# A change to a kernel

A Trainium2 kernel in Tile for eight cores. Each change is traced through the code before it is run; then its result is given, and at the end why.

## The inputs

From the reference program:

~~~python
kernel_name = 'mk_flamingo_gated_d2_seqx_r4_c39691'
~~~

The reference program's inputs, by name, type and shape, before any split over the cores:

~~~text
x: bfloat16 [2, 512, 1024]
ctx_4096: bfloat16 [2, 1024, 1024]
g_xattn: bfloat16 [2]
g_ffn: bfloat16 [2]
L0_xattn_x1_scale: bfloat16 [1]
L0_xattn_x1_zp: bfloat16 [1]
L0_xattn_x2_scale: bfloat16 [1]
L0_xattn_x2_zp: bfloat16 [1]
L0_ffn_W_org: bfloat16 [1024, 1024]
L0_ffn_lora_down: bfloat16 [8, 1024, 64]
L0_ffn_lora_up: bfloat16 [8, 64, 1024]
L0_ffn_lora_keys: bfloat16 [8, 128]
L0_ffn_Wq: bfloat16 [128, 1024]
L1_xattn_Wq: bfloat16 [1024, 1024]
L1_xattn_Wk: bfloat16 [1024, 256]
L1_xattn_Wv: bfloat16 [1024, 256]
L1_xattn_Wo: bfloat16 [1024, 1024]
L1_ffn_gate_w: bfloat16 [1025, 3]
L1_ffn_gate_b: bfloat16 [3]
L1_ffn_w1: bfloat16 [3, 1024, 1024]
L1_ffn_b1: bfloat16 [3, 1024]
L1_ffn_w2: bfloat16 [3, 1024, 1024]
L1_ffn_b2: bfloat16 [3, 1024]
~~~

## The kernel

This version passes the check below.

~~~python
import math
import numpy as np
import concourse.bass as bass
import concourse.tile as tile
from concourse import mybir
F32 = mybir.dt.float32
BF = mybir.dt.bfloat16
U8 = mybir.dt.uint8
AF = mybir.ActivationFunctionType
ALU = mybir.AluOpType
AX = mybir.AxisListType
PSUM = bass.MemoryType.PSUM
GROUPS = [list(range(8))]
D = 1024
KT = 8
HD = 32
def input_shard_spec():
    return {
        "x": ("core_a", ("core_b", "hbm"), None),
        "ctx_4096": ("core_a", None, None),
        "L0_ffn_W_org": (("core_a", "core_b", "hbm"), None),
    }
def kernel(tc, ins, outs):
    nc = tc.nc
    out = outs[0]
    S, V, A, P, T = nc.sync, nc.vector, nc.scalar, nc.gpsimd, nc.tensor
    ident_np = np.eye(128, dtype=np.float32)
    vt = np.zeros((8, 128, 2), np.float32)
    bm = np.zeros((8, 128, 16), np.float32)
    for r in range(8):
        row = (r % 4) * 128 + np.arange(128)
        vl = int(512 * 0.3)
        vt[r, :, 0] = (row < vl) / (vl * 1024.0)
        vt[r, :, 1] = (row >= vl) / ((512 - vl) * 1024.0)
        for R in range(8):
            bm[r, :, R] = float(R // 4 == r // 4)
            bm[r, :, 8 + R] = float(R == 4 * (r // 4))
    ident_d = nc.inline_tensor(ident_np, name="ident_np")
    vt_d = nc.inline_tensor(vt.reshape(8 * 128, 2), name="vt_np")
    bm_d = nc.inline_tensor(bm.reshape(8 * 128, 16), name="bm_np")
    import contextlib
    with contextlib.ExitStack() as es:
        wp = es.enter_context(tc.tile_pool(name="wp", bufs=6))
        cp = es.enter_context(tc.tile_pool(name="cp", bufs=1))
        xp = es.enter_context(tc.tile_pool(name="xp", bufs=2))
        sp = es.enter_context(tc.tile_pool(name="sp", bufs=4))
        p2 = es.enter_context(tc.tile_pool(name="p2", bufs=3, space=PSUM))
        p1 = es.enter_context(tc.tile_pool(name="p1", bufs=2, space=PSUM))
        pid = nc.sync.partition_id()
        pidg = nc.gpsimd.partition_id()
        x_bf = cp.tile([128, D], BF, name="x_bf")
        S.dma_start(out=x_bf[:], in_=ins["x"][0])
        craw = wp.tile([128, KT, D], BF, name="craw", tag="w")
        cv = ins["ctx_4096"][0].rearrange("(k p) n -> p k n", p=128)
        sc_bf = cp.tile([128, 8], BF, name="sc_bf")
        for i, (nm, w) in enumerate(
            (("g_xattn", 2), ("g_ffn", 2), ("L0_xattn_x1_scale", 1), ("L0_xattn_x1_zp", 1),
             ("L0_xattn_x2_scale", 1), ("L0_xattn_x2_zp", 1))
        ):
            c0 = i * 2 if i < 2 else i + 2
            A.dma_start(out=sc_bf[:, c0:c0 + w], in_=ins[nm][None, :].to_broadcast([128, w]))
        for k in range(0, KT, 2):
            S.dma_start(out=craw[:, k:k + 2, :], in_=cv[:, k:k + 2, :])
        wo_raw = cp.tile([128, D], BF, name="wo_raw")
        S.dma_start(out=wo_raw[:], in_=ins["L0_ffn_W_org"][:, :])
        ident = cp.tile([128, 128], BF, name="ident")
        P.dma_start(out=ident[:], in_=ident_d[:, :])
        vtm = cp.tile([128, 2], F32, name="vtm")
        P.dma_start(out=vtm[:], in_=vt_d[bass.ds(pidg * 128, 128), :])
        bmm = cp.tile([128, 16], F32, name="bmm")
        P.dma_start(out=bmm[:], in_=bm_d[bass.ds(pidg * 128, 128), :])
        cown = cp.tile([128, 2, D], BF, name="cown")
        S.dma_start(
            out=cown[:],
            in_=ins["ctx_4096"][0, bass.ds((pid % 4) * 256, 256), :].rearrange("(k p) n -> p k n", p=128),
        )
        wkv = cp.tile([128, 2, KT, 256], BF, name="wkv")
        S.dma_start(out=wkv[:, 0], in_=ins["L1_xattn_Wk"].rearrange("(k p) n -> p k n", p=128))
        S.dma_start(out=wkv[:, 1], in_=ins["L1_xattn_Wv"].rearrange("(k p) n -> p k n", p=128))
        lwq = cp.tile([128, D], BF, name="lwq")
        S.dma_start(out=lwq[:], in_=ins["L0_ffn_Wq"][:, :])
        lkeys = cp.tile([8, 128], BF, name="lkeys")
        A.dma_start(out=lkeys[:], in_=ins["L0_ffn_lora_keys"][:, :])
        lora = wp.tile([128, 2, KT, 512], BF, name="lora", tag="w")
        ldv = ins["L0_ffn_lora_down"].rearrange("e (k p) r -> p k e r", p=128)
        for k in range(KT):
            S.dma_start(
                out=lora[:, 0, k, :].rearrange("p (e r) -> p e r", e=8), in_=ldv[:, k]
            )
        lup = lora[:, 1].rearrange("p k n -> p (k n)").rearrange("p (j n) -> p j n", j=4)
        S.dma_start(
            out=lup, in_=ins["L0_ffn_lora_up"].rearrange("e r n -> (e r) n").rearrange("(j p) n -> p j n", p=128)
        )
        gw_bf = cp.tile([128, KT, 3], BF, name="gw_bf")
        A.dma_start(out=gw_bf[:], in_=ins["L1_ffn_gate_w"][0:D, :].rearrange("(k p) n -> p k n", p=128))
        gwl = cp.tile([128, 6], BF, name="gwl")
        A.dma_start(out=gwl[:, 0:3], in_=ins["L1_ffn_gate_w"][D:D + 1, :].to_broadcast([128, 3]))
        A.dma_start(out=gwl[:, 3:6], in_=ins["L1_ffn_gate_b"][None, :].to_broadcast([128, 3]))
        b1T = cp.tile([128, 3, KT], BF, name="b1T")
        for e in range(3):
            A.dma_start(out=b1T[:, e, :], in_=ins["L1_ffn_b1"][e].rearrange("(k p) -> p k", p=128))
        b2 = cp.tile([1, 3, D], BF, name="b2")
        A.dma_start(out=b2[:], in_=ins["L1_ffn_b2"][None, :, :])
        def load_w(name, ap):
            t = wp.tile([128, KT, D], BF, name=name, tag="w")
            S.dma_start(out=t[:], in_=ap)
            return t
        sc = cp.tile([128, 8], F32, name="sc")
        V.tensor_copy(sc[:], sc_bf[:])
        rs = cp.tile([128, 2], F32, name="rs")
        V.reciprocal(rs[:, 0:1], sc[:, 4:5])
        V.reciprocal(rs[:, 1:2], sc[:, 6:7])
        tg = cp.tile([128, 4], F32, name="tg")
        A.activation(tg[:], sc[:, 0:4], AF.Tanh)
        c1 = cp.tile([128, 1], F32, name="c1")
        V.tensor_scalar(c1[:], tg[:, 0:1], sc[:, 4:5], sc[:, 6:7], ALU.mult, ALU.mult)
        nhalf = cp.tile([128, 1], F32, name="nhalf")
        V.memset(nhalf[:], -0.5)
        ones_bf = cp.tile([128, 128], BF, name="ones_bf")
        V.memset(ones_bf[:], 1.0)
        ones_f = cp.tile([1, 128], F32, name="ones_f")
        V.memset(ones_f[:], 1.0)
        def stats(xt):
            st = sp.tile([128, 2, 6], F32, name="st")
            for i in range(2):
                V.bn_stats(st[:, i, :], xt[:, i * 512:(i + 1) * 512])
            mv = sp.tile([128, 2], F32, name="mv")
            V.bn_aggr(mv[:], st[:])
            ve = sp.tile([128, 1], F32, name="ve")
            V.tensor_scalar(ve[:], mv[:, 1:2], 1e-5, None, ALU.add)
            rstd = sp.tile([128, 1], F32, name="rstd")
            P.tensor_tensor(rstd[:], ve[:], nhalf[:], ALU.pow)
            nmr = sp.tile([128, 1], F32, name="nmr")
            V.tensor_scalar(nmr[:], mv[:, 0:1], rstd[:], -1.0, ALU.mult, ALU.mult)
            return mv, rstd, nmr
        def transpose_to(dst, src_bf, sub=None):
            pt = p1.tile([128, KT, 128], BF, name="pt", tag="b1")
            for k in range(KT):
                T.transpose(pt[:, k, :], src_bf[:, k * 128:(k + 1) * 128], ident[:])
            if sub is None:
                V.tensor_copy(dst[:, 0:4, :], pt[:, 0:4, :])
                A.copy(dst[:, 4:8, :], pt[:, 4:8, :])
            else:
                V.tensor_scalar(dst[:], pt[:], sub, None, ALU.subtract)
        def norm_T(xt, name):
            mv, rstd, nmr = stats(xt)
            h = xp.tile([128, D], BF, name="h")
            V.tensor_scalar(h[:], xt[:], rstd[:], nmr[:], ALU.mult, ALU.add)
            hT = xp.tile([128, KT, 128], BF, name="hT")
            transpose_to(hT, h)
            return hT, rstd, nmr
        _, rstd, nmr = stats(x_bf)
        qa = sp.tile([128, 2], F32, name="qa")
        V.tensor_scalar(qa[:, 0:1], rstd[:], rs[:, 0:1], None, ALU.mult)
        V.tensor_scalar(qa[:, 1:2], nmr[:], rs[:, 0:1], sc[:, 5:6], ALU.mult, ALU.add)
        q1u = cp.tile([128, D], U8, name="q1u")
        V.tensor_scalar(q1u[:], x_bf[:], qa[:, 0:1], qa[:, 1:2], ALU.mult, ALU.add)
        q1b = cp.tile([128, D], BF, name="q1b")
        V.tensor_scalar(q1b[:], q1u[:], sc[:, 5:6], None, ALU.subtract)
        q1T = xp.tile([128, KT, 128], BF, name="hT")
        transpose_to(q1T, q1b)
        q2 = wp.tile([128, KT, D], BF, name="q2", tag="w")
        q2u = cp.tile([128, KT, D], U8, name="q2u")
        for k in range(KT):
            eng = (A, P)[k % 2]
            if eng is A:
                A.activation(q2u[:, k, :], craw[:, k, :], AF.Identity, scale=rs[:, 1:2], bias=sc[:, 7:8])
            else:
                P.tensor_scalar(q2u[:, k, :], craw[:, k, :], rs[:, 1:2], sc[:, 7:8], ALU.mult, ALU.add)
            V.tensor_scalar(q2[:, k, :], q2u[:, k, :], sc[:, 7:8], None, ALU.subtract)
        def gemm(ps, hT, w, first=True, last=True, wsel=None):
            for n in range(2):
                for k in range(KT):
                    T.matmul(ps[:, n * 512:(n + 1) * 512], lhsT=hT[:, k, :], rhs=w(k, n),
                             start=first and k == 0, stop=last and k == KT - 1)
        ps_a = p2.tile([128, D], F32, name="ps_a", tag="b2")
        gemm(ps_a, q1T, lambda k, n: q2[:, k, n * 512:(n + 1) * 512])
        x1 = xp.tile([128, D], F32, name="xres")
        for n in range(2):
            s = slice(n * 512, (n + 1) * 512)
            V.scalar_tensor_tensor(x1[:, s], ps_a[:, s], c1[:], x_bf[:, s], ALU.mult, ALU.add)
        wT = cp.tile([128, KT, 128], BF, name="wT")
        transpose_to(wT, wo_raw)
        wTall = wp.tile([128, 8, KT * 128], BF, name="wTall", tag="w")
        with tc.collective(replica_groups=GROUPS, shared_outs=[wTall[:]], sems=1, stream="w") as cc:
            inc = cc.remote_dma_broadcast_einops(
                wTall[:], wT[:].rearrange("p k n -> p (k n)"), remote_sem=cc.sems[0], repeat="R p f -> S p R f")
            cc.wait_inc(cc.sems[0], inc, acquire=[wTall[:]])
        wTv = wTall[:].rearrange("p r (k o) -> p r k o", k=KT)
        cT = cp.tile([128, KT, 256], BF, name="cT")
        for t in range(2):
            pt = p1.tile([128, KT, 128], BF, name="pt", tag="b1")
            for k in range(KT):
                T.transpose(pt[:, k, :], cown[:, t, k * 128:(k + 1) * 128], ident[:])
            A.copy(cT[:, :, t * 128:(t + 1) * 128], pt[:])
        kvo = cp.tile([128, 1024], BF, name="kvo")
        ps_kv = p2.tile([128, 1024], F32, name="ps_kv", tag="b2")
        for g in range(2):
            for k in range(KT):
                T.matmul(ps_kv[:, g * 256:(g + 1) * 256], lhsT=wkv[:, 0, k, g * 128:(g + 1) * 128],
                         rhs=cT[:, k, :], start=k == 0, stop=k == KT - 1)
        for t in range(2):
            for k in range(KT):
                T.matmul(ps_kv[:, 512 + t * 256:512 + (t + 1) * 256], lhsT=cT[:, k, t * 128:(t + 1) * 128],
                         rhs=wkv[:, 1, k, :], start=k == 0, stop=k == KT - 1)
        A.copy(kvo[:], ps_kv[:])
        kvall = wp.tile([128, 8, 1024], BF, name="kvall", tag="w")
        with tc.collective(replica_groups=GROUPS, shared_outs=[kvall[:]], sems=1, stream="kv") as cc:
            inc = cc.remote_dma_broadcast_einops(
                kvall[:], kvo[:], remote_sem=cc.sems[0], repeat="R p f -> S p R f")
            cc.wait_inc(cc.sems[0], inc, acquire=[kvall[:]])
        kvs = cp.tile([128, 4, 1024], BF, name="kvs")
        S.dma_start(out=kvs[:], in_=kvall[:, bass.ds((pid // 4) * 4, 4), :])
        def KTap(g, row0, k0, kn):
            v = kvs[row0:row0 + 32, :, g * 256:(g + 1) * 256]
            r0 = k0 // 256
            if kn >= 256:
                return v[:, r0:r0 + kn // 256, :]
            return v[:, r0, k0 % 256:k0 % 256 + kn]
        def Vap(kt, kv):
            return kvs[:, kt // 2, 512 + (kt % 2) * 256 + kv * 32:512 + (kt % 2) * 256 + kv * 32 + 32]
        pk = p1.tile([128, 64], F32, name="pk", tag="b1")
        pkb = pk[:].bitcast(BF)
        T.transpose(pkb[:, 0:8], lkeys[:], ident[0:8, 0:8])
        kT = cp.tile([128, 8], BF, name="kT")
        V.tensor_copy(kT[:], pkb[:, 0:8])
        pg = p1.tile([128, KT, 8], F32, name="pg", tag="b1")
        for k in range(KT):
            T.matmul(pg[:, k, :], lhsT=lwq[:, k * 128:(k + 1) * 128], rhs=kT[:], start=True, stop=True)
        Gm = cp.tile([128, KT, 8], BF, name="Gm")
        V.tensor_scalar(Gm[:], pg[:], 1.0 / (512.0 * math.sqrt(128.0)), None, ALU.mult)
        h1T, _, _ = norm_T(x1, "h1")
        pr = p1.tile([8, 128], F32, name="pr", tag="b1")
        for k in range(KT):
            T.matmul(pr[:], lhsT=Gm[:, k, :], rhs=h1T[:, k, :], start=k == 0, stop=k == KT - 1)
        pl = cp.tile([8, 1], F32, name="pl")
        V.reduce_sum(pl[:], pr[:], axis=AX.X)
        plall = cp.tile([8, 8, 1], F32, name="plall")
        with tc.collective(replica_groups=GROUPS, shared_outs=[plall[:]], sems=1, stream="s") as cc:
            inc = cc.remote_dma_broadcast_einops(
                plall[:], pl[:], remote_sem=cc.sems[0], repeat="R p f -> S p R f")
            cc.wait_inc(cc.sems[0], inc, acquire=[plall[:]])
        ps_b = p2.tile([128, D], F32, name="ps_b", tag="b2")
        gemm(ps_b, h1T, lambda k, n: wTv[:, 4 * n:4 * n + 4, k, :], last=False)
        pd = p1.tile([128, 4, 128], F32, name="pd", tag="b1")
        for j in range(4):
            for k in range(KT):
                T.matmul(pd[:, j, :], lhsT=lora[:, 0, k, j * 128:(j + 1) * 128], rhs=h1T[:, k, :],
                         start=k == 0, stop=k == KT - 1)
        lg = sp.tile([8, 8], F32, name="lg")
        V.tensor_tensor(lg[:], plall[:, :, 0], bmm[0:8, 0:8], ALU.mult)
        ls = sp.tile([8, 1], F32, name="ls")
        V.reduce_sum(ls[:], lg[:], axis=AX.X)
        identf = cp.tile([8, 8], F32, name="identf")
        V.tensor_copy(identf[:], ident[0:8, 0:8])
        lsb = sp.tile([8, 128], F32, name="lsb")
        V.tensor_copy(lsb[:], ls[:].to_broadcast([8, 128]))
        pc = p1.tile([128, 8], F32, name="pc", tag="b1")
        T.matmul(pc[:], lhsT=lsb[:], rhs=identf[:], start=True, stop=True)
        nmx = sp.tile([128, 1], F32, name="nmx")
        V.tensor_reduce(nmx[:], pc[:], AX.X, ALU.max, negate=True)
        ce = sp.tile([128, 8], F32, name="ce")
        cs = sp.tile([128, 1], F32, name="cs")
        A.activation(ce[:], pc[:], AF.Exp, bias=nmx[:], accum_out=cs[:])
        cr = sp.tile([128, 1], F32, name="cr")
        V.reciprocal(cr[:], cs[:])
        cf = sp.tile([128, 4], F32, name="cf")
        for hh in range(2):
            q = slice(64 * hh, 64 * hh + 64)
            V.tensor_scalar(cf[q, :], ce[q, hh:8:2], cr[q, :], None, ALU.mult)
        hlT = cp.tile([128, 4, 128], BF, name="hlT")
        for j in range(4):
            V.tensor_scalar(hlT[:, j, :], pd[:, j, :], cf[:, j:j + 1], None, ALU.mult)
        for n in range(2):
            for j in range(4):
                T.matmul(ps_b[:, n * 512:(n + 1) * 512], lhsT=hlT[:, j, :], rhs=lup[:, j, n * 512:(n + 1) * 512],
                         start=False, stop=j == 3)
        x2 = xp.tile([128, D], F32, name="xres")
        for n in range(2):
            s = slice(n * 512, (n + 1) * 512)
            V.scalar_tensor_tensor(x2[:, s], ps_b[:, s], tg[:, 2:3], x1[:, s], ALU.mult, ALU.add)
        wq = load_w("wq", ins["L1_xattn_Wq"].rearrange("(k p) n -> p k n", p=128))
        wqp = wp.tile([128, KT, D], BF, name="wqp", tag="w")
        for k in range(KT):
            for g in range(2):
                P.tensor_copy(
                    wqp[:, k, g * 512:(g + 1) * 512].rearrange("p (j l d) -> p j l d", j=4, l=4),
                    wq[:, k, g * 512:(g + 1) * 512].rearrange("p (l j d) -> p j l d", j=4, l=4),
                )
        wo = wp.tile([128, KT, D], BF, name="wo", tag="w")
        wov = ins["L1_xattn_Wo"].rearrange("(g l j d) n -> g j l d n", g=2, l=4, j=4)
        for g in range(2):
            for l in range(4):
                S.dma_start(out=wo[32 * l:32 * l + 32, 4 * g:4 * g + 4, :],
                            in_=wov[g, :, l].rearrange("j d n -> d j n"))
        w1 = [load_w(f"w1_{e}", ins["L1_ffn_w1"][e].rearrange("(k p) n -> p k n", p=128)) for e in range(3)]
        w2 = [load_w(f"w2_{e}", ins["L1_ffn_w2"][e].rearrange("(k p) n -> p k n", p=128)) for e in range(3)]
        h2T, _, _ = norm_T(x2, "h2")
        QT = cp.tile([128, 2, 4, 128], BF, name="QT")
        for g in range(2):
            pq = p1.tile([128, 4, 128], F32, name="pq", tag="b1")
            for j in range(4):
                for k in range(KT):
                    T.matmul(pq[:, j, :], lhsT=wqp[:, k, g * 512 + j * 128:g * 512 + (j + 1) * 128], rhs=h2T[:, k, :], start=k == 0, stop=k == KT - 1)
            A.activation(QT[:, g], pq[:], AF.Copy, scale=HD ** -0.5)
        O = cp.tile([128, 2, 4, 4, HD], BF, name="O")
        ap_ = es.enter_context(tc.tile_pool(name="attn", bufs=2))
        for g in range(2):
            for j in range(4):
                for l in range(4):
                    r = slice(32 * l, 32 * l + 32)
                    psS = p2.tile([128, D], F32, name="psS", tag="b2")
                    for n in range(2):
                        T.matmul(psS[:, n * 512:(n + 1) * 512], lhsT=QT[r, g, j, :],
                                 rhs=KTap(g, 32 * l, n * 512, 512), start=True, stop=True)
                    nm = sp.tile([128, 1], F32, name="nm")
                    V.tensor_reduce(nm[:], psS[:], AX.X, ALU.max, negate=True)
                    Pm = ap_.tile([128, D], BF, name="Pm")
                    sm = sp.tile([128, 1], F32, name="sm")
                    A.activation(Pm[:], psS[:], AF.Exp, bias=nm[:], accum_out=sm[:])
                    rm = sp.tile([128, 1], F32, name="rm")
                    V.reciprocal(rm[:], sm[:])
                    PT = ap_.tile([128, KT, 128], BF, name="PT")
                    transpose_to(PT, Pm)
                    po = p1.tile([128, HD], F32, name="po", tag="b1")
                    for k in range(KT):
                        T.matmul(po[:], lhsT=PT[:, k, :], rhs=Vap(k, 4 * g + l), start=k == 0, stop=k == KT - 1)
                    V.tensor_scalar(O[:, g, j, l, :], po[:], rm[:], None, ALU.mult)
        OT = xp.tile([128, KT, 128], BF, name="hT")
        transpose_to(OT, O[:].rearrange("p g j l d -> p (g j l d)"))
        ps_o = p2.tile([128, D], F32, name="ps_o", tag="b2")
        gemm(ps_o, OT, lambda k, n: wo[:, k, n * 512:(n + 1) * 512])
        x3 = xp.tile([128, D], F32, name="xres")
        for n in range(2):
            s = slice(n * 512, (n + 1) * 512)
            V.scalar_tensor_tensor(x3[:, s], ps_o[:, s], tg[:, 1:2], x2[:, s], ALU.mult, ALU.add)
        h3T, rstd, nmr = norm_T(x3, "h3")
        junk = cp.tile([128, D], BF, name="junk")
        rsum = sp.tile([128, 1], F32, name="rsum")
        A.activation(junk[:], x3[:], AF.Abs, scale=rstd[:], bias=nmr[:], accum_out=rsum[:])
        pgl = p1.tile([128, 3], F32, name="pgl", tag="b1")
        for k in range(KT):
            T.matmul(pgl[:], lhsT=h3T[:, k, :], rhs=gw_bf[:, k, :], start=k == 0, stop=k == KT - 1)
        gwlf = cp.tile([128, 6], F32, name="gwlf")
        V.tensor_copy(gwlf[:], gwl[:])
        glg = sp.tile([128, 3], F32, name="glg")
        V.tensor_tensor(glg[:], pgl[:], gwlf[:, 3:6], ALU.add)
        pst = p1.tile([1, 2], F32, name="pst", tag="b1")
        T.matmul(pst[:], lhsT=rsum[:], rhs=vtm[:], start=True, stop=True)
        pay = cp.tile([8, 8], F32, name="pay")
        V.memset(pay[:], 0.0)
        V.tensor_copy(pay[0:1, 0:2], pst[:])
        V.tensor_copy(pay[0:1, 2:5], glg[0:1, :])
        gall = cp.tile([8, 8, 8], F32, name="gall")
        with tc.collective(replica_groups=GROUPS, shared_outs=[gall[:]], sems=1, stream="s") as cc:
            inc = cc.remote_dma_broadcast_einops(
                gall[:], pay[:], remote_sem=cc.sems[0], repeat="R p f -> S p R f")
            cc.wait_inc(cc.sems[0], inc, acquire=[gall[:]])
        acts = []
        for e, fn in ((0, AF.Tanh), (1, AF.Gelu), (2, AF.Silu)):
            pp_ = p2.tile([128, KT, 128], F32, name="pp_", tag="b2")
            b1f = sp.tile([128, KT], F32, name="b1f")
            V.tensor_copy(b1f[:], b1T[:, e, :])
            aT = cp.tile([128, KT, 128], BF, name=f"aT{e}")
            for f in range(KT):
                for k in range(KT):
                    T.matmul(pp_[:, f, :], lhsT=w1[e][:, k, f * 128:(f + 1) * 128], rhs=h3T[:, k, :],
                             start=k == 0, stop=k == KT - 1)
                A.activation(aT[:, f, :], pp_[:, f, :], fn, bias=b1f[:, f:f + 1])
            acts.append(aT)
        pgb = p1.tile([128, 64], F32, name="pgb", tag="b1")
        T.matmul(pgb[:], lhsT=ones_f[:], rhs=gall[0:1].rearrange("p r f -> p (r f)"), start=True, stop=True)
        gb = sp.tile([128, 8, 8], F32, name="gb")
        V.tensor_copy(gb[:], pgb[:].rearrange("p (r f) -> p r f", r=8))
        vts = sp.tile([128, 5], F32, name="vts")
        tmpg = sp.tile([128, 8], F32, name="tmpg")
        for f in range(5):
            m0 = 0 if f < 2 else 8
            V.tensor_tensor(tmpg[:], gb[:, :, f], bmm[:, m0:m0 + 8], ALU.mult)
            V.reduce_sum(vts[:, f:f + 1], tmpg[:], axis=AX.X)
        rat = sp.tile([128, 1], F32, name="rat")
        V.tensor_scalar(rat[:], vts[:, 0:1], 1e-8, None, ALU.add)
        V.reciprocal(rat[:], rat[:])
        V.tensor_tensor(rat[:], rat[:], vts[:, 1:2], ALU.mult)
        LG = sp.tile([128, 2, 3], F32, name="LG")
        V.scalar_tensor_tensor(LG[:, 0, :], gwlf[:, 0:3], rat[:], glg[:], ALU.mult, ALU.add)
        V.scalar_tensor_tensor(LG[:, 1, :], gwlf[:, 0:3], rat[:], vts[:, 2:5], ALU.mult, ALU.add)
        mx = sp.tile([128, 1], F32, name="mx")
        V.tensor_reduce(mx[:], LG[:, 0, :], AX.X, ALU.max)
        nmx2 = sp.tile([128, 1], F32, name="nmx2")
        V.tensor_scalar(nmx2[:], mx[:], -1.0, None, ALU.mult)
        gs = sp.tile([128, 3], F32, name="gs")
        gsum = sp.tile([128, 1], F32, name="gsum")
        A.activation(gs[:], LG[:, 0, :], AF.Exp, bias=nmx2[:], accum_out=gsum[:])
        gr = sp.tile([128, 1], F32, name="gr")
        V.reciprocal(gr[:], gsum[:])
        V.tensor_scalar(gs[:], gs[:], gr[:], None, ALU.mult)
        v1 = sp.tile([128, 1], F32, name="v1")
        V.tensor_reduce(v1[:], gs[:], AX.X, ALU.max)
        t1 = sp.tile([128, 4], F32, name="t1")
        V.tensor_tensor(t1[:, 0:1], gs[:, 0:1], gs[:, 1:2], ALU.min)
        V.tensor_tensor(t1[:, 1:2], gs[:, 0:1], gs[:, 1:2], ALU.max)
        V.tensor_tensor(t1[:, 2:3], t1[:, 1:2], gs[:, 2:3], ALU.min)
        V.tensor_tensor(t1[:, 3:4], t1[:, 0:1], t1[:, 2:3], ALU.max)
        den = sp.tile([128, 1], F32, name="den")
        V.scalar_tensor_tensor(den[:], v1[:], 1e-8, t1[:, 3:4], ALU.add, ALU.add)
        V.reciprocal(den[:], den[:])
        V.tensor_tensor(den[:], den[:], tg[:, 3:4], ALU.mult)
        wv = sp.tile([128, 2], F32, name="wv")
        V.tensor_tensor(wv[:, 0:1], v1[:], den[:], ALU.mult)
        V.tensor_tensor(wv[:, 1:2], t1[:, 3:4], den[:], ALU.mult)
        gt = sp.tile([128, 3], F32, name="gt")
        V.tensor_tensor(gt[:, 0:1], LG[:, 1, 0:1], LG[:, 1, 1:2], ALU.is_ge)
        V.tensor_tensor(gt[:, 1:2], LG[:, 1, 0:1], LG[:, 1, 2:3], ALU.is_ge)
        V.tensor_tensor(gt[:, 2:3], LG[:, 1, 1:2], LG[:, 1, 2:3], ALU.is_ge)
        rk = sp.tile([128, 3], F32, name="rk")
        V.scalar_tensor_tensor(rk[:, 0:1], gt[:, 0:1], -1.0, gt[:, 1:2], ALU.mult, ALU.subtract)
        V.tensor_scalar(rk[:, 0:1], rk[:, 0:1], 2.0, None, ALU.add)
        V.scalar_tensor_tensor(rk[:, 1:2], gt[:, 0:1], 1.0, gt[:, 2:3], ALU.add, ALU.subtract)
        V.tensor_tensor(rk[:, 2:3], gt[:, 1:2], gt[:, 2:3], ALU.add)
        cgt = sp.tile([128, 2, 3], F32, name="cgt")
        V.tensor_scalar(cgt[:, 0, :], rk[:], 0.0, wv[:, 0:1], ALU.is_equal, ALU.mult)
        V.tensor_scalar(cgt[:, 1, :], rk[:], 1.0, wv[:, 1:2], ALU.is_equal, ALU.mult)
        cg = sp.tile([128, 3], F32, name="cg")
        V.tensor_tensor(cg[:], cgt[:, 0, :], cgt[:, 1, :], ALU.add)
        acc = x3
        ofin = cp.tile([128, D], BF, name="ofin")
        for e in range(3):
            pe = p2.tile([128, D], F32, name="pe", tag="b2")
            for n in range(2):
                s = slice(n * 512, (n + 1) * 512)
                T.matmul(pe[:, s], lhsT=ones_bf[0:1, :], rhs=b2[:, e, s], start=True, stop=False)
                for k in range(KT):
                    T.matmul(pe[:, s], lhsT=acts[e][:, k, :], rhs=w2[e][:, k, s], start=False, stop=k == KT - 1)
            dst = ofin if e == 2 else xp.tile([128, D], F32, name="xres")
            for n in range(2):
                s = slice(n * 512, (n + 1) * 512)
                V.scalar_tensor_tensor(dst[:, s], pe[:, s], cg[:, e:e + 1], acc[:, s], ALU.mult, ALU.add)
            acc = dst
        oall = wp.tile([128, 8, D], BF, name="oall", tag="w")
        with tc.collective(replica_groups=GROUPS, shared_outs=[oall[:]], sems=1, stream="o") as cc:
            inc = cc.remote_dma_broadcast_einops(
                oall[:], ofin[:], remote_sem=cc.sems[0], repeat="R p f -> S p R f")
            cc.wait_inc(cc.sems[0], inc, acquire=[oall[:]])
        S.dma_start(out=out.rearrange("b (r p) n -> p (b r) n", p=128), in_=oall[:])
~~~

## The check

Each version is built for the chip and then run in the instruction-level simulator with its race detector on. The run must end, and the outputs must be finite and agree with the reference within bounds. A version can fail by a data race, a semaphore race, a deadlock, NaN or inf, wrong values, a read of memory that it has not written, or a refusal by the build. The simulator fills memory that was never written with NaN and refuses most reads of bytes that still belong to an earlier tile. Tile gives a tile its slot at its first write; tiles of one tag take their slots in the order in which the code first writes them, while other ready work may be reordered; a deadlock over slots is found when the kernel is built.

## Change 1, to the kernel above

~~~diff
--- before.py
+++ after.py
@@ -3,6 +3,9 @@
 import concourse.bass as bass
 import concourse.tile as tile
 from concourse import mybir
+from concourse.libnrt import PhysicalAddress
+from concourse.kernels.custom_comms import subchip_allgather
+from concourse.kernels.custom_comms.operand import DstId, remote_transfer
 F32 = mybir.dt.float32
 BF = mybir.dt.bfloat16
 U8 = mybir.dt.uint8
@@ -11,6 +14,7 @@
 AX = mybir.AxisListType
 PSUM = bass.MemoryType.PSUM
 GROUPS = [list(range(8))]
+N_ARMS = subchip_allgather.NODE * (1 if subchip_allgather.plan(4, 0) == subchip_allgather.plan(4, 1) else 4)
 D = 1024
 KT = 8
 HD = 32
@@ -40,7 +44,7 @@
     bm_d = nc.inline_tensor(bm.reshape(8 * 128, 16), name="bm_np")
     import contextlib
     with contextlib.ExitStack() as es:
-        wp = es.enter_context(tc.tile_pool(name="wp", bufs=6))
+        wp = es.enter_context(tc.tile_pool(name="wp", bufs=7))
         cp = es.enter_context(tc.tile_pool(name="cp", bufs=1))
         xp = es.enter_context(tc.tile_pool(name="xp", bufs=2))
         sp = es.enter_context(tc.tile_pool(name="sp", bufs=4))
@@ -61,7 +65,9 @@
             A.dma_start(out=sc_bf[:, c0:c0 + w], in_=ins[nm][None, :].to_broadcast([128, w]))
         for k in range(0, KT, 2):
             S.dma_start(out=craw[:, k:k + 2, :], in_=cv[:, k:k + 2, :])
-        wo_raw = cp.tile([128, D], BF, name="wo_raw")
+        early = wp.tile([128, 8 * D], BF, name="early", tag="w")
+        early2 = wp.tile([128, 8 * D], BF, name="early2", tag="w")
+        wo_raw = early2[:, 4096:5120]
         S.dma_start(out=wo_raw[:], in_=ins["L0_ffn_W_org"][:, :])
         ident = cp.tile([128, 128], BF, name="ident")
         P.dma_start(out=ident[:], in_=ident_d[:, :])
@@ -69,15 +75,15 @@
         P.dma_start(out=vtm[:], in_=vt_d[bass.ds(pidg * 128, 128), :])
         bmm = cp.tile([128, 16], F32, name="bmm")
         P.dma_start(out=bmm[:], in_=bm_d[bass.ds(pidg * 128, 128), :])
-        cown = cp.tile([128, 2, D], BF, name="cown")
+        cown = early[:, 0:2048].rearrange("p (a n) -> p a n", a=2)
         S.dma_start(
             out=cown[:],
             in_=ins["ctx_4096"][0, bass.ds((pid % 4) * 256, 256), :].rearrange("(k p) n -> p k n", p=128),
         )
-        wkv = cp.tile([128, 2, KT, 256], BF, name="wkv")
+        wkv = early[:, 2048:6144].rearrange("p (a k n) -> p a k n", a=2, k=KT)
         S.dma_start(out=wkv[:, 0], in_=ins["L1_xattn_Wk"].rearrange("(k p) n -> p k n", p=128))
         S.dma_start(out=wkv[:, 1], in_=ins["L1_xattn_Wv"].rearrange("(k p) n -> p k n", p=128))
-        lwq = cp.tile([128, D], BF, name="lwq")
+        lwq = early2[:, 6144:7168]
         S.dma_start(out=lwq[:], in_=ins["L0_ffn_Wq"][:, :])
         lkeys = cp.tile([8, 128], BF, name="lkeys")
         A.dma_start(out=lkeys[:], in_=ins["L0_ffn_lora_keys"][:, :])
@@ -120,6 +126,14 @@
         V.memset(ones_bf[:], 1.0)
         ones_f = cp.tile([1, 128], F32, name="ones_f")
         V.memset(ones_f[:], 1.0)
+        K2 = [cp.tile([128, D], BF, name=f"K2_{u}") for u in range(4)]
+        V2 = cp.tile([128, KT, 8, 64], BF, name="V2")
+        m4z = [cp.tile([128, 4, 128], BF, name=f"m4z{u}") for u in range(4)]
+        for u in range(4):
+            P.memset(K2[u][32:64, :], 1.0)
+            P.memset(K2[u][96:128, :], 1.0)
+            P.memset(m4z[u][:], 0.0)
+        P.memset(V2[:], 1.0)
         def stats(xt):
             st = sp.tile([128, 2, 6], F32, name="st")
             for i in range(2):
@@ -160,7 +174,7 @@
         q1T = xp.tile([128, KT, 128], BF, name="hT")
         transpose_to(q1T, q1b)
         q2 = wp.tile([128, KT, D], BF, name="q2", tag="w")
-        q2u = cp.tile([128, KT, D], U8, name="q2u")
+        q2u = early2[:, 0:4096].bitcast(U8).rearrange("p (k n) -> p k n", k=KT)
         for k in range(KT):
             eng = (A, P)[k % 2]
             if eng is A:
@@ -179,21 +193,21 @@
         for n in range(2):
             s = slice(n * 512, (n + 1) * 512)
             V.scalar_tensor_tensor(x1[:, s], ps_a[:, s], c1[:], x_bf[:, s], ALU.mult, ALU.add)
-        wT = cp.tile([128, KT, 128], BF, name="wT")
+        wT = early2[:, 5120:6144].rearrange("p (k n) -> p k n", k=KT)
         transpose_to(wT, wo_raw)
         wTall = wp.tile([128, 8, KT * 128], BF, name="wTall", tag="w")
         with tc.collective(replica_groups=GROUPS, shared_outs=[wTall[:]], sems=1, stream="w") as cc:
             inc = cc.remote_dma_broadcast_einops(
-                wTall[:], wT[:].rearrange("p k n -> p (k n)"), remote_sem=cc.sems[0], repeat="R p f -> S p R f")
+                wTall[:], early2[:, 5120:6144], remote_sem=cc.sems[0], repeat="R p f -> S p R f")
             cc.wait_inc(cc.sems[0], inc, acquire=[wTall[:]])
         wTv = wTall[:].rearrange("p r (k o) -> p r k o", k=KT)
-        cT = cp.tile([128, KT, 256], BF, name="cT")
+        cT = early[:, 6144:8192].rearrange("p (k n) -> p k n", k=KT)
         for t in range(2):
             pt = p1.tile([128, KT, 128], BF, name="pt", tag="b1")
             for k in range(KT):
                 T.transpose(pt[:, k, :], cown[:, t, k * 128:(k + 1) * 128], ident[:])
             A.copy(cT[:, :, t * 128:(t + 1) * 128], pt[:])
-        kvo = cp.tile([128, 1024], BF, name="kvo")
+        kvo = early2[:, 7168:8192]
         ps_kv = p2.tile([128, 1024], F32, name="ps_kv", tag="b2")
         for g in range(2):
             for k in range(KT):
@@ -204,21 +218,28 @@
                 T.matmul(ps_kv[:, 512 + t * 256:512 + (t + 1) * 256], lhsT=cT[:, k, t * 128:(t + 1) * 128],
                          rhs=wkv[:, 1, k, :], start=k == 0, stop=k == KT - 1)
         A.copy(kvo[:], ps_kv[:])
-        kvall = wp.tile([128, 8, 1024], BF, name="kvall", tag="w")
-        with tc.collective(replica_groups=GROUPS, shared_outs=[kvall[:]], sems=1, stream="kv") as cc:
-            inc = cc.remote_dma_broadcast_einops(
-                kvall[:], kvo[:], remote_sem=cc.sems[0], repeat="R p f -> S p R f")
-            cc.wait_inc(cc.sems[0], inc, acquire=[kvall[:]])
         kvs = cp.tile([128, 4, 1024], BF, name="kvs")
-        S.dma_start(out=kvs[:], in_=kvall[:, bass.ds((pid // 4) * 4, 4), :])
-        def KTap(g, row0, k0, kn):
-            v = kvs[row0:row0 + 32, :, g * 256:(g + 1) * 256]
-            r0 = k0 // 256
-            if kn >= 256:
-                return v[:, r0:r0 + kn // 256, :]
-            return v[:, r0, k0 % 256:k0 % 256 + kn]
-        def Vap(kt, kv):
-            return kvs[:, kt // 2, 512 + (kt % 2) * 256 + kv * 32:512 + (kt % 2) * 256 + kv * 32 + 32]
+        with tc.collective(replica_groups=GROUPS, shared_outs=[kvs[:]], sems=2, stream="kv") as cc:
+            passed = cc.remote_sem_update_broadcast(cc.sems[1]).ins
+            for arm in tc.SwitchCoreId([mybir.EngineType.Pool], n=N_ARMS):
+                me = subchip_allgather.plan(4, arm.node_id_4 & 1)[arm.pa.phys]
+                cc.remote_dma_fused([
+                    remote_transfer(
+                        dst_ids=[DstId(rid=PhysicalAddress.from_phys(w.dst).rid, pnc=PhysicalAddress.from_phys(w.dst).pnc)],
+                        dma_engine_mask=w.engines, remote_sem=cc.sems[0].sem, src=kvo[:], dst=kvs[:, me.rank, :])
+                    for w in me.writes])
+            cc.wait_inc(cc.sems[0], 16, acquire=[kvs[:]])
+            cc.wait_inc(cc.sems[1], passed.remote_sem_inc(), acquire=[kvs[:]])
+        for r4 in range(4):
+            P.tensor_copy(
+                V2[:, 2 * r4:2 * r4 + 2].rearrange("p t v c -> p (t v) c")[:, :, 0:HD],
+                kvs[:, r4, 512:1024].rearrange("p (x d) -> p x d", d=HD))
+        for g in range(2):
+            for a in range(2):
+                for i in range(2):
+                    P.tensor_copy(
+                        K2[2 * g + a][64 * i:64 * i + HD, :].rearrange("p (r c) -> p r c", r=4),
+                        kvs[64 * i + 32 * a:64 * i + 32 * a + HD, :, g * 256:(g + 1) * 256])
         pk = p1.tile([128, 64], F32, name="pk", tag="b1")
         pkb = pk[:].bitcast(BF)
         T.transpose(pkb[:, 0:8], lkeys[:], ident[0:8, 0:8])
@@ -296,38 +317,63 @@
         w1 = [load_w(f"w1_{e}", ins["L1_ffn_w1"][e].rearrange("(k p) n -> p k n", p=128)) for e in range(3)]
         w2 = [load_w(f"w2_{e}", ins["L1_ffn_w2"][e].rearrange("(k p) n -> p k n", p=128)) for e in range(3)]
         h2T, _, _ = norm_T(x2, "h2")
-        QT = cp.tile([128, 2, 4, 128], BF, name="QT")
+        Q2 = [cp.tile([128, 4, 128], BF, name=f"Q2_{u}") for u in range(4)]
         for g in range(2):
             pq = p1.tile([128, 4, 128], F32, name="pq", tag="b1")
             for j in range(4):
                 for k in range(KT):
                     T.matmul(pq[:, j, :], lhsT=wqp[:, k, g * 512 + j * 128:g * 512 + (j + 1) * 128], rhs=h2T[:, k, :], start=k == 0, stop=k == KT - 1)
-            A.activation(QT[:, g], pq[:], AF.Copy, scale=HD ** -0.5)
-        O = cp.tile([128, 2, 4, 4, HD], BF, name="O")
-        ap_ = es.enter_context(tc.tile_pool(name="attn", bufs=2))
-        for g in range(2):
+            A.activation(Q2[2 * g][:], pq[:], AF.Copy, scale=HD ** -0.5)
+            for i in range(2):
+                V.tensor_scalar(Q2[2 * g + 1][64 * i:64 * i + 32], pq[64 * i + 32:64 * i + 64], HD ** -0.5, None, ALU.mult)
+        ap_ = es.enter_context(tc.tile_pool(name="attn", bufs=3))
+        OT = xp.tile([128, KT, 128], BF, name="hT")
+        nms = [cp.tile([128, 4, 2], F32, name=f"nm{u}") for u in range(4)]
+        def sub_max(u, j):
+            for i in range(2):
+                ps = p2.tile([128, D], F32, name="psM", tag="b2")
+                for n in range(2):
+                    T.matmul(ps[:, n * 512:(n + 1) * 512], lhsT=Q2[u][64 * i:64 * i + 32, j, :],
+                             rhs=K2[u][64 * i:64 * i + 32, n * 512:(n + 1) * 512], start=True, stop=True)
+                V.tensor_reduce(nms[u][:, j, i:i + 1], ps[:], AX.X, ALU.max, negate=True)
+        def put_max(u):
+            V.tensor_copy(m4z[u][:, :, 32:128:64], nms[u][:])
+            pt = p1.tile([128, 4, 128], F32, name="ptm", tag="b1")
             for j in range(4):
-                for l in range(4):
-                    r = slice(32 * l, 32 * l + 32)
-                    psS = p2.tile([128, D], F32, name="psS", tag="b2")
-                    for n in range(2):
-                        T.matmul(psS[:, n * 512:(n + 1) * 512], lhsT=QT[r, g, j, :],
-                                 rhs=KTap(g, 32 * l, n * 512, 512), start=True, stop=True)
-                    nm = sp.tile([128, 1], F32, name="nm")
-                    V.tensor_reduce(nm[:], psS[:], AX.X, ALU.max, negate=True)
-                    Pm = ap_.tile([128, D], BF, name="Pm")
-                    sm = sp.tile([128, 1], F32, name="sm")
-                    A.activation(Pm[:], psS[:], AF.Exp, bias=nm[:], accum_out=sm[:])
-                    rm = sp.tile([128, 1], F32, name="rm")
-                    V.reciprocal(rm[:], sm[:])
-                    PT = ap_.tile([128, KT, 128], BF, name="PT")
-                    transpose_to(PT, Pm)
-                    po = p1.tile([128, HD], F32, name="po", tag="b1")
-                    for k in range(KT):
-                        T.matmul(po[:], lhsT=PT[:, k, :], rhs=Vap(k, 4 * g + l), start=k == 0, stop=k == KT - 1)
-                    V.tensor_scalar(O[:, g, j, l, :], po[:], rm[:], None, ALU.mult)
-        OT = xp.tile([128, KT, 128], BF, name="hT")
-        transpose_to(OT, O[:].rearrange("p g j l d -> p (g j l d)"))
+                T.matmul(pt[:, j, :], lhsT=m4z[u][:, j, :], rhs=ident[:], start=True, stop=True)
+            for i in range(2):
+                V.tensor_copy(Q2[u][64 * i + 32:64 * i + 33], pt[64 * i + 32:64 * i + 33])
+        for j in range(4):
+            sub_max(0, j)
+        put_max(0)
+        for u in range(4):
+            g, a = u // 2, u % 2
+            po = p1.tile([128, 512], F32, name="po", tag="b1")
+            pts = [None] * KT
+            def pv(kt):
+                for i in range(2):
+                    T.matmul(po[64 * i:64 * i + 64, :], lhsT=V2[:, kt, 4 * g + a + 2 * i, :], rhs=pts[kt][:, i, :],
+                             start=kt == 0, stop=kt == KT - 1)
+            for kt in range(KT):
+                ps = p2.tile([128, 2, 512], F32, name="psS", tag="b2")
+                for i in range(2):
+                    T.matmul(ps[:, i, :], lhsT=K2[u][64 * i:64 * i + 33, kt * 128:(kt + 1) * 128],
+                             rhs=Q2[u][64 * i:64 * i + 33].rearrange("p j q -> p (j q)"), start=True, stop=True)
+                pts[kt] = ap_.tile([128, 2, 512], BF, name="PT")
+                A.activation(pts[kt][:], ps[:], AF.Exp)
+                if kt > 0:
+                    pv(kt - 1)
+                if u < 3 and kt % 2 == 1:
+                    sub_max(u + 1, kt // 2)
+            if u < 3:
+                put_max(u + 1)
+            pv(KT - 1)
+            poS = ap_.tile([128, 512], F32, name="poS")
+            V.tensor_copy(poS[:], po[:])
+            for i in range(2):
+                l = a + 2 * i
+                P.tensor_tensor(OT[32 * l:32 * l + 32, 4 * g:4 * g + 4, :].rearrange("p j q -> p (j q)"),
+                                poS[64 * i:64 * i + 32, :], poS[64 * i + 32:64 * i + 64, :], ALU.divide)
         ps_o = p2.tile([128, D], F32, name="ps_o", tag="b2")
         gemm(ps_o, OT, lambda k, n: wo[:, k, n * 512:(n + 1) * 512])
         x3 = xp.tile([128, D], F32, name="xres")
~~~

### Trace

1. Hunks in order.
   - Imports and `N_ARMS` bring in a planned all-gather.
   - `wp` goes from 6 to 7 slots of 16 KiB.
   - `early` and `early2` (tag `w`) now hold `wo_raw`, `cown`, `wkv`, `lwq`, `q2u`, `wT`, `cT` and `kvo`.
   - `K2`, `V2` and `m4z` are new and filled by Pool memsets.
   - `kvall` and its DMA go. `kvs` is filled by `remote_dma_fused` with two semaphores, then Pool copies make `V2` and `K2`.
   - Attention is rewritten with keys on partitions, using `Q2`, `nms`, `poS`, tags `b1` and `b2`, and `attn` at bufs=3.

2. Do the views overlap? In `early2`, `q2u` takes 0:4096 bf16, which is 8192 bytes for 8*1024 U8. Then come `wo_raw` 4096:5120, `wT` 5120:6144, `lwq` 6144:7168 and `kvo` 7168:8192. In `early`, `cown` is 0:2048, `wkv` 2048:6144 (2*8*256) and `cT` 6144:8192 (8*256). All are disjoint and every shape multiplies out.

3. Do the slots of tag `w` cycle? First writes run craw, early2, early, lora, q2, wTall, wq: seven tiles in seven slots. wqp needs one release, and craw's last reader is the `q2u` loop. wo, w1_0 and w1_1 can take early2, early and q2, whose readers (`ps_kv`, `pg`, the sends, `ps_a`) all precede x2. w1_2 and w2_0 take lora and wTall after `ps_b`; w2_1 takes wq after the wqp copies; w2_2 takes wqp after `pq`. oall takes wo after `ps_o`. The sync queue blocks on w2_2 until the `pq` matmuls are done, and those need nothing later on that queue. The removed `kvs` DMA also leaves that queue. No cycle.

4. Space in bytes.
   - `wp`: 7*16384 = 114688.
   - `cp` large tiles: x_bf 2048, b2 6144, K2 8192, V2 8192, m4z 4096, q1u 1024, q1b 2048, kvs 8192, hlT 1024, Q2 4096, junk 2048, aT 6144, ofin 2048, giving 55296. Small ones, padded to 32, come to about 2432.
   - `xp`: 2*8192 = 16384. `sp`: about 1856*4 = 7424. `attn`: 3*(2048+2048) = 12288.
   - Total is about 208512. The Trainium skill gives about 208 KiB usable, 212992 bytes. Roughly 4.4 KiB remain, so it fits.

5. PSUM: `b2` is 3 slots of two banks, `b1` 2 slots of one, eight in all. Within unit u, `po` holds one `b1` slot from pv(0), and `ptm` takes the other before pv(7). The next `po` comes after both copies out. `psS` and `psM` leave `b2` after Exp or the max. No slot waits on a later tile.

6. The gather. `dst=kvs[:, me.rank, :]` with `wait_inc(cc.sems[0], 16, ...)`, and a separate `sems[1]` that every core broadcasts. Does 16 mean all four blocks? That depends on `w.engines` in `plan(4, ...)`, and the group mapping likewise; those lines are not printed. Nothing printed contradicts 16 as the sum over four sources. The two semaphores have separate purposes, so one increment cannot meet the other wait. `kvs` has no earlier writer and is in `shared_outs`, as `kvall` was.

7. Could `wo` overwrite `kvo` or `wT` while a send still reads it? They now lie in a recycled slot, formerly in `cp`. The send names `src=kvo[:]`, so the read is on an instruction that Tile tracks, and the release of `early2` depends on all accessors. How a fused remote send reports its source read is not printed; this remains a residual risk.

8. `V2`: for r4=0, t=0, v=0 the source is columns 512:544; for r4=3, t=1, v=7 it is 992:1024. Old `Vap` used `512 + (kt % 2) * 256 + kv * 32` with kt=2*r4+t, the same address. Columns 32:64 keep the memset 1.0. Pool writes the memset first and Tile orders the overlapping copy after it.

9. `K2`: u=2g+a, i: destination rows 64i:64i+32, source rows 64i+32a, so l=a+2i. For u=3, i=1 the source is 96:128, columns 256:512. Key order r*256+c matches kt*128+p in `V2`. Rows 32 and 96 stay 1.0. The Pool copy for a=1 moves rows between partition offsets 32 and 0; the Trainium skill does not forbid an operand shift there, though it describes each core as serving its own 16 partitions.

10. `Q2`: `pq` holds partition 32l+d. Even u takes all rows, so rows 0:32 and 64:96 are l=0 and 2. Odd u writes rows 64i:64i+32 from `pq[64i+32:64i+64]`, l=1 and 3. Are rows 33:64 of odd tiles read unwritten? Scores read `64 * i:64 * i + 33`, rows 0 to 32 and 64 to 96, and `put_max` writes 32 and 96. The unwritten rows are not touched.

11. `put_max`: columns `32:128:64` are 32 and 96, matching shape [128,4,2]. All other columns are zeroed by memset. The matmul gives pt[m,j,q]=m4z[q,j,m], so rows 32 and 96 hold the negated maxima. Four start=True groups share a bank on disjoint columns; each is one matmul, so the clearing of bits changes no data. bf16 rounding of the maximum shifts numerator and denominator alike, and cancels.

12. Loop at u=0: kt=0 makes scores and Exp; kt=1 adds pv(0) and sub_max(1,0); kt=3 gives j=1; kt=7 gives pv(6) and sub_max(1,3); then put_max(1) and pv(7). u=3 skips the maxima. All four j values are filled before each put_max. `PT` has at most two live tiles in three slots.

13. Row tiles: i=0 and i=1 write `ps[:, i, :]`, different banks. In `psM` each i has its own tile. `po[64 * i:64 * i + 64]` uses both column halves of a bank under one full-row contraction, and each half clears only its own quadrants. The two accumulations do not disturb one another.

14. Output: `po` rows 64i:64i+32 are the weighted V, the next 32 the sums. The divide goes to `OT[32 * l:32 * l + 32, 4 * g:4 * g + 4, :]`, partition 32l+d and chunk 4g+j, as the old transpose of `O` gave. Is the instruction legal? Its SBUF inputs start in different quadrants. The Trainium skill reports a back-end refusal (NCC_IBIR297) for such `tensor_tensor` operands, on its Vector page; whether it reaches Pool is not stated. Operands are SBUF (`poS` is a copy), so Pool touches no PSUM. Sums contain exp of about 0, so no division by zero.

15. Weighing: indices, slots, banks and space all close. The riskiest new access is the remote write into `kvs`, closed by `cc.wait_inc(cc.sems[0], 16, acquire=[kvs[:]])` as far as printed lines show. Next is the Pool divide with mixed quadrants, which would be a build refusal. The forecast is a pass.

Verdict before the run: it passes the check (chance of passing: 75 in 100).

### Result

The version was refused by the build.

~~~text
AssertionError: tensor_tensor on nc.gpsimd: divide with in0 dt.float32, in1 dt.float32 and out dt.bfloat16 has no Pool-engine datapath: with a floating-point out the Pool engine runs only pow, or add, subtract and mult on floating-point inputs (neuron-cc: NCC_IBIR766 "the Pool engine only supports pow/add/subtract/mult for float TensorTensor", or NCC_IXCG966 / NCC_IXCG083 when in0 is a 32- or 64-bit integer); use nc.vector.tensor_tensor
~~~

## Trying a fix

The message refuses `P.tensor_tensor(OT[...], ..., ALU.divide)`. Both inputs are slices of `poS`, `dt.float32`, and `OT` is `dt.bfloat16`. With a floating-point output, a `tensor_tensor` on Pool has only pow, or add, subtract and mult on floating-point inputs. Change 1 added this line. Step 14 weighed the operands' quadrants, not the operation.

A repair must divide rows 64i to 64i+31 of `po` by the sums in the next 32 rows. Moving the same line to `V` would keep two SBUF inputs starting in different quadrants, which the Trainium skill's VectorE page says is refused. So `V.reciprocal` reads the sums from `po` and writes at row 64i of `poS`. `V` then multiplies one PSUM input by one SBUF input. The other printed Pool `tensor_tensor`, in `stats`, uses pow, which is allowed.

~~~diff
--- before.py
+++ after.py
@@ -370,9 +370,9 @@
             pv(KT - 1)
             poS = ap_.tile([128, 512], F32, name="poS")
-            V.tensor_copy(poS[:], po[:])
             for i in range(2):
                 l = a + 2 * i
-                P.tensor_tensor(OT[32 * l:32 * l + 32, 4 * g:4 * g + 4, :].rearrange("p j q -> p (j q)"),
-                                poS[64 * i:64 * i + 32, :], poS[64 * i + 32:64 * i + 64, :], ALU.divide)
+                V.reciprocal(poS[64 * i:64 * i + 32, :], po[64 * i + 32:64 * i + 64, :])
+                V.tensor_tensor(OT[32 * l:32 * l + 32, 4 * g:4 * g + 4, :].rearrange("p j q -> p (j q)"),
+                                po[64 * i:64 * i + 32, :], poS[64 * i:64 * i + 32, :], ALU.mult)
         ps_o = p2.tile([128, D], F32, name="ps_o", tag="b2")
         gemm(ps_o, OT, lambda k, n: wo[:, k, n * 512:(n + 1) * 512])
~~~

No Pool divide remains, and the multiply has one PSUM and one SBUF input. The unwritten rows of `poS` are never read, and the sums are positive. `po` keeps its `b1` slot until the two multiplies, which wait on no later tile. No space is added. Faults behind the refusal remain possible: the planned gather into `kvs`, whose counts rest on unprinted lines, and the tight SBUF total. A pass is more likely than not. Chance of passing: 74 in 100.

The patched version passed the check.

The run confirms the cause: without the Pool divide the version builds and its outputs agree with the reference. It was not run on a chip. The patch cures the fault for the check and adds no ordering beyond data dependencies. It gives up the division on Pool and the early copy out of `po`, which now stays in its `b1` slot until both multiplies.

## Why change 1 failed

The rule comes from the message: whether a `tensor_tensor` operation exists on Pool depends on the operation and the dtypes, and the message names no operand placement. It objects at the first such line, at u=0, i=0. Operand values, slots and timing play no part.

Before the change, each head was normalised on the Vector engine, by `V.reciprocal(rm[:], sm[:])` and `V.tensor_scalar(O[:, g, j, l, :], po[:], rm[:], None, ALU.mult)`, so no divide reached Pool.

On a chip. The build refuses this version, so no program exists and nothing reaches a chip.

The trace in hindsight. Step 14 went wrong. It asked "Is the instruction legal?" and tested only start quadrants, PSUM access and division by zero, never whether Pool has `ALU.divide` for float operands. Step 15 then ranked the line only for "mixed quadrants". The printed code showed the operation, engine and dtypes together. `ALU.divide` on `P` appears nowhere in the passing kernel, whose only Pool `tensor_tensor` is `ALU.pow`. The code marks the place to doubt, and the message supplies the rule.

The quadrant suspicion was not reported by the refused build, and the pass does not test it, since the patched version has no such Pool instruction.

The count of 16 in step 6 rests on `subchip_allgather.plan`, whose lines are not printed. The patched version passed with the gather unchanged.

Step 4's total of 208512 bytes adds up from its parts and leaves about 4.4 KiB. The patch adds no tile, and the patched version was built.

To carry over. When a change puts a new ALU operation on the Pool engine, check that operation against what Pool runs for those dtypes, separately from operand placement. By this message a float-output `tensor_tensor` there is limited to pow, or to add, subtract and mult on floating-point inputs. Such a divide can become a reciprocal and a multiply, both on the Vector engine, as in the patch.
